# A change to a kernel

A Trainium2 kernel in raw Bass. Each change is traced through the code before it is run; then its result is given, and at the end why.

## The inputs

The reference program's inputs, by name, type and shape:

~~~text
x: float32 [16, 256, 128]
ctx_512: float32 [16, 64, 64]
L0_attn_qkv_w: float32 [128, 384]
L0_attn_qkv_b: float32 [384]
L0_attn_out_w: float32 [128, 128]
L0_attn_out_b: float32 [128]
L0_xattn_Wk: float32 [128, 128]
L0_xattn_bk: float32 [128]
L0_xattn_Wq: float32 [128, 128]
L0_xattn_bq: float32 [128]
L0_xattn_Wv: float32 [128, 128]
L0_xattn_bv: float32 [128]
L0_xattn_Wck: float32 [64, 128]
L0_xattn_bck: float32 [128]
L0_xattn_Wcq: float32 [128, 128]
L0_xattn_bcq: float32 [128]
L0_xattn_Wcv: float32 [64, 128]
L0_xattn_bcv: float32 [128]
L0_xattn_Wp: float32 [128, 128]
L0_xattn_bp: float32 [128]
L0_ffn_gate_w: float32 [128, 4]
L0_ffn_gate_b: float32 [4]
L0_ffn_dp_w1: float32 [128, 64]
L0_ffn_dp_b1: float32 [64]
L0_ffn_dp_w2: float32 [64, 1]
L0_ffn_dp_b2: float32 [1]
L0_ffn_ew1: float32 [4, 128, 256]
L0_ffn_eb1: float32 [4, 256]
L0_ffn_ew2: float32 [4, 256, 128]
L0_ffn_eb2: float32 [4, 128]
L1_attn_Wqkv: float32 [384, 128]
L1_attn_bqkv: float32 [384]
L1_attn_Wgate: float32 [128, 128]
L1_attn_bgate: float32 [128]
L1_attn_Wout: float32 [128, 128]
L1_attn_bout: float32 [128]
L1_attn_pos_bias: float32 [68, 16]
L1_attn_offsets: int32 [68]
L1_xattn_Wq: float32 [128, 128]
L1_xattn_Wkv: float32 [256, 64]
L1_xattn_Wo: float32 [128, 128]
L1_ffn_Wg: float32 [128, 8]
L1_ffn_gamma: float32 [8, 128]
L1_ffn_beta: float32 [8, 128]
L1_ffn_W1: float32 [8, 128, 512]
L1_ffn_b1: float32 [8, 512]
L1_ffn_W2: float32 [8, 512, 128]
L1_ffn_b2: float32 [8, 128]
L2_attn_Wqkv_w: float32 [384, 128]
L2_attn_Wqkv_b: float32 [384]
L2_attn_out_w: float32 [128, 128]
L2_attn_out_b: float32 [128]
L2_xattn_Wq: float32 [128, 128]
L2_xattn_bq: float32 [128]
L2_xattn_Wk: float32 [64, 128]
L2_xattn_bk: float32 [128]
L2_xattn_Wv: float32 [64, 128]
L2_xattn_bv: float32 [128]
L2_xattn_Wo: float32 [128, 128]
L2_xattn_bo: float32 [128]
L2_ffn_g1: float32 [128]
L2_ffn_w_qkv: float32 [128, 384]
L2_ffn_w_o: float32 [128, 128]
L2_ffn_g2: float32 [128]
L2_ffn_w_router: float32 [128, 8]
L2_ffn_w1: float32 [8, 128, 256]
L2_ffn_w2: float32 [8, 256, 128]
L3_attn_w_qkv: float32 [384, 128]
L3_attn_w_proj: float32 [128, 128]
L3_attn_b_proj: float32 [128]
L3_xattn_Wq: float32 [128, 1024]
L3_xattn_Wk: float32 [64, 1024]
L3_xattn_Wv: float32 [64, 1024]
L3_xattn_Wo: float32 [1024, 128]
L3_xattn_bo: float32 [128]
L3_ffn_keys: float32 [16, 128]
L3_ffn_w1: float32 [16, 512, 128]
L3_ffn_b1: float32 [16, 512]
L3_ffn_w2: float32 [16, 128, 512]
L3_ffn_b2: float32 [16, 128]
L3_ffn_rw: float32 [16, 128]
L3_ffn_rb: float32 [16]
~~~

## The kernel

This version passes the check below. Parts that the changes do not touch are left out, as marked.

~~~python
import concourse.bass as bass
from concourse import mybir
from contextlib import ExitStack
import numpy as np
F32 = mybir.dt.float32
BF16 = mybir.dt.bfloat16
I32 = mybir.dt.int32
ALU = mybir.AluOpType
ACT = mybir.ActivationFunctionType
AX = mybir.AxisListType
NCH = 8
START, STOP = 0, 12
RS8 = float(8 ** -0.5)
NEG = -1e30
class Tok:
    def __init__(self, sem=None, val=0):
        self.sem, self.val, self.used = sem, val, False
class Queues:
    def __init__(self, nc, ctx):
        self.nc, self.ctx = nc, ctx
        self.q = {k: [] for k in ("pe", "act", "dve", "pool", "sp")}
        self.nsem = 0
        self.dsems = []
        self.new_phase()
    def sem(self, name):
        self.nsem += 1
        return self.ctx.enter_context(self.nc.semaphore(f"{name}{self.nsem}"))
    def new_phase(self):
        self.sems = {k: self.sem("s_" + k) for k in ("pe", "act", "dve", "pool")}
    def add(self, eng, waits, fn):
        t = Tok(self.sems.get(eng))
# ... lines 32 to 42 left out
    def count(self):
        n = {}
        for eng in ("pe", "act", "dve", "pool"):
            for fn, waits, t in self.q[eng]:
                if t is not None and t.used:
                    n[t.sem.name] = n.get(t.sem.name, 0) + 1
                    t.val = n[t.sem.name]
    def emit(self, eng, e):
        seen = {}
        for fn, waits, t in self.q[eng]:
            need = {}
            for w in waits:
                if seen.get(w.sem.name, 0) < w.val and need.get(w.sem.name, (None, 0))[1] < w.val:
# ... lines 56 to 62 left out
class Slot:
    def __init__(self, ap):
        self.ap, self.rel, self.held = ap, [], False
    def take(self):
        assert not self.held
        self.held = True
        return self.rel
    def free(self, *toks):
        self.held = False
# ... lines 72 to 82 stand in the diff
        Q.dsems.append(self)
    def dma(self, waits, out, in_, eng="sp"):
        self.n += 16
        sem = self.sem
        self.Q.add(eng, waits, lambda e: e.dma_start(out, in_).then_inc(sem, 16)).used = False
# ... lines 88 to 96 stand in the diff
            try:
                next(g)
            except StopIteration:
                live.remove(g)
        t += 1
def program(nc, A, out, stop=12):
    ctx = ExitStack()
    with ctx:
        Q = Queues(nc, ctx)
        def sb(name, shape, dt=F32):
            return ctx.enter_context(nc.sbuf_tensor(name, shape, dt))
        def mm(w, o, l, r, s=True, t=True):
            return Q.add("pe", w, lambda e: e.matmul(o, l, r, start=s, stop=t))
        def tr(w, o, i, idn):
            return Q.add("pe", w, lambda e: e.transpose(o, i, idn))
        def act(w, o, i, f=ACT.Copy, scale=1.0, bias=0.0):
            return Q.add("act", w, lambda e: e.activation(o, i, f, bias=bias, scale=scale))
        def tt(w, o, a, b, op, eng="dve"):
            return Q.add(eng, w, lambda e: e.tensor_tensor(o, a, b, op))
        def ts(w, o, a, s1, s2, op0, op1=None, eng="dve"):
# ... lines 117 to 121 left out
        def red(w, o, i, op):
            return Q.add("dve", w, lambda e: e.tensor_reduce(o, i, axis=AX.X, op=op))
        def cp(w, o, i, eng="dve"):
            return Q.add(eng, w, lambda e: e.tensor_copy(o, i))
        def ms(w, o, v, eng="pool"):
            return Q.add(eng, w, lambda e: e.memset(o, v))
        def rcp(w, o, i):
            return Q.add("dve", w, lambda e: e.reciprocal(o, i))
        X = sb("X", [128, 32, 128])
        XT = sb("XT", [128, 4096])
        xtok = [None] * NCH
        xttok = [None] * NCH
        xtfree = [[] for _ in range(NCH)]
        PS = ctx.enter_context(nc.psum_tensor("ps", [128, 8, 512], F32))
        bank = [Slot(PS[:, i, :]) for i in range(8)]
        class Banks:
            def __init__(self, groups):
                self.groups, self.n = groups, 0
            def take(self):
                g = self.groups[self.n % len(self.groups)]
                self.n += 1
                w = [list(bank[i].take()) for i in g]
                ap = PS[:, g[0]:g[0] + len(g), :]
                class H:
                    pass
                h = H()
                h.ap = ap if len(g) > 1 else PS[:, g[0], :]
                def free(*toks):
                    for i in g:
                        bank[i].free(*toks)
                h.free = free
                return h, w
        MX = Banks([[0], [1]])
        ST = Banks([[2, 3], [4, 5]])
        PV = Banks([[6]])
        PJ = Banks([[7]])
# ... lines 158 to 164 stand in the diff
        mskK = sb("mskK", [128, 128], BF16)
        ones1 = sb("ones1", [1, 128])
        t = s_const.dma(None, idf[:, :], A["c_ident"])
        t = s_const.dma(None, mskQ[:, :].bitcast(F32), A["c_maskq"])
        t = s_const.dma(None, mskK[:, :].bitcast(F32), A["c_maskk"])
        t_c = s_const.dma(None, ones1[:, :], A["c_ones"][0:1, 0:128])
        pmask = sb("pmask", [128, 2])
        t_c = s_const.dma(None, pmask[:, :], A["c_pmask"])
        t_idb = cp(t_c, idb[:, :], idf[:, :])
# ... lines 174 to 181 left out
        VA = [sb(f"VA{i}", [128, 64, 9]) for i in range(2)]
        zt = []
        for i in range(2):
# ... lines 185 to 187 left out
            for par in range(2):
                o1 = ks_one.dma(z, KS[i][96 + 2 * par:98 + 2 * par, 8 * par:8 * par + 8, :].bitcast(F32),
                                A["c_one2"].rearrange("p (a b) -> p a b", a=8))
            zq = ms(None, QS[i][96:128, :, :].bitcast(I32), 0, eng="dve")
            zv = ms(None, VA[i][:, :, 8:9], 1.0, eng="dve")
# ... lines 193 to 198 stand in the diff
        VAr = Ring([Slot(VA[i]) for i in range(2)])
        for i in range(2):
            KSr.slots[i].rel = list(zt[i])
            QSr.slots[i].rel = list(zt[i])
            VAr.slots[i].rel = list(zt[i])
# ... lines 204 to 209 stand in the diff
        GG = ring("GG", 1, [128, 512])
        HH = ring("HH", 3, [128, 3, 512], BF16)
# ... lines 212 to 227 stand in the diff
            hh, wh = HH.take()
            t1 = act([ts_, wh], hh.ap[:, 0, 0:w], src[:, 0:w])
            t2 = tt([ts_, t1], src[:, 0:w], src[:, 0:w], hh.ap[:, 0, 0:w], ALU.subtract, eng="pool")
            t3 = act(t2, hh.ap[:, 1, 0:w], src[:, 0:w])
            t4 = tt([t2, t3], hh.ap[:, 2, 0:w], src[:, 0:w], hh.ap[:, 1, 0:w], ALU.subtract, eng="pool")
            return hh, [t1, t3, t4], t4
        def stack_q(hh, ht, slot, wslot):
            t = None
            for par in range(2):
                for s in range(6):
                    t = slot.ds.dma([ht, wslot], slot.ap[48 * par + 8 * s:48 * par + 8 * s + 8, :, :],
                                    hh.ap[64 * par:64 * par + 64, QSLOT[s], :])
            return t
        def stack_k(hh, ht, slot, wslot):
            t = None
            for par in range(2):
                for s in range(6):
                    t = slot.ds.dma([ht, wslot], slot.ap[48 * par + 8 * s:48 * par + 8 * s + 8, 8 * par:8 * par + 8, :],
                                    hh.ap[64 * par:64 * par + 64, KSLOT[s], :])
            return t
        def project(xt, xtt, W, wt, b, rope):
# ... lines 249 to 262 left out
            pj, wp = PJ.take()
            t3 = mm([wp], pj.ap, W[1], xt)
            bias1 = b[1] if b is not None else 0.0
            t4 = stt([t3, wg], gg.ap[:, :], pj.ap, bias1, rope[1], ALU.add, ALU.mult)
            pj.free(t4)
# ... lines 268 to 285 stand in the diff
                t3 = tr([t2, wp, t_idb], pb[0:32, 128 * qt:128 * qt + 128], mb.ap[:, qt, :], idb[:, :])
            mb.free(t3)
# ... lines 288 to 401 stand in the diff
                t1 = tr([to, wp, t_c], pj.ap[:, 128 * qt:128 * qt + 128], oo.ap[:, qt, :], idf[:, :])
            oo.free(t1)
            t2 = act([t1, wot], ot.ap[:, 256 * bb:256 * bb + 256], pj.ap[:, 0:256])
            pj.free(t2)
            return t2
        EPS = 1e-5
# ... lines 408 to 438 left out
        def transpose_x(c, src, t4):
            pj, wp = PJ.take()
            for i in range(4):
                t5 = tr([t4, wp, t_c], pj.ap[:, 128 * i:128 * i + 128], src[:, i, :], idf[:, :])
            t6 = act([t5, xtfree[c]], XT[:, 512 * c:512 * c + 512], pj.ap)
            pj.free(t6)
            xttok[c] = t6
# ... lines 446 to 458 stand in the diff
                    X[:, 4 * c:4 * c + 4, :], ALU.add)
            pj.free(t2)
            yield
            if keep is not None:
# ... lines 463 to 474 left out
            else:
                yield from xn(c, t4)
            yield
        def values(c, xt, xtt, Wv, wt, bv):
            va, wv = VAr.take()
# ... lines 480 to 542 stand in the diff
            turn = 0
            done = [[], []]
        def load_weights(names):
            Q_ = {}
# ... lines 547 to 564 stand in the diff
            Q_["half"] = half
            return Q_
        def weights_done(wd):
            WL.done[wd["half"]] = ends()
        SELF = [("q0", "wq"), ("q1", "wqs"), ("k0", "wk"), ("k1", "wks"), ("v", "wv"), ("o", "wo"),
# ... lines 570 to 580 left out
        def rope_tables(name, after):
            ds = DSem(Q, "d_rope")
            C, S = BIG[:, 0:512], BIG[:, 512:1024]
# ... lines 584 to 586 left out
        CT = sb("CT", [64, 2048])
        ct_t = DSem(Q, "d_ct").dma(None, CT[:, :], A["ctxT"])
        KC = BIG[:, 0:8192].bitcast(BF16).rearrange("p (a b q k) -> p a b q k", a=8, b=16, q=2)
        VB = BIG[:, 8192:8192 + 2304].rearrange("p (b a k) -> p b a k", b=16, a=8)
        class BigMem:
            free = None
        def cross_setup(Wk, bk, Wv, bv, wt):
# ... lines 594 to 599 left out
            for n in range(2):
# ... lines 601 to 623 left out
                kt = [k1, k2, kone]
            for r in range(4):
                pj, wp = PJ.take()
                for i in range(4):
# ... lines 628 to 642 stand in the diff
                    mx, wx = MX.take()
                    for i in range(4):
                        blk = 4 * half + i
                        t1 = mm([wx, qd, kct], mx.ap[:, 128 * i:128 * i + 128],
                                qs.ap[0:96, blk, 256 * bb + 128 * qt:256 * bb + 128 * qt + 128],
                                KC[0:96, blk, b, :, :].rearrange("p a k -> p (a k)"))
                    t2 = red([t1, wm], m3.ap[:, 8 * half:8 * half + 8, qt],
# ... lines 650 to 662 stand in the diff
                for i in range(4):
                    blk = 4 * half + i
                    t3 = mm([wst, dm], sv[:, i, :], KC[0:100, blk, b, :, :].rearrange("p a k -> p (a k)"),
                            qs.ap[0:100, blk, 256 * bb:256 * bb + 256])
                pt, wpt = PT.take()
                t4 = act([t3, wpt], pt.ap.rearrange("p (a k) -> p a k", a=2), st.ap, ACT.Exp, scale=RS8)
# ... lines 669 to 684 stand in the diff
            yield
            hq, hqt, fr = split3(ff.ap, tf, 512)
            ff.free(fr)
            qd = stack_q(hq, hqt, qs, wq)
# ... lines 689 to 694 stand in the diff
                tot = to_ot(oo, to, ot, wot, bb)
# ... lines 696 to 702 stand in the diff
                rr, wr = RR.take()
                t5 = rms_scale(c, t4, rr, wr, own)
                yield
                pj, wp = PJ.take()
                for i in range(4):
                    t6 = tr([t5, wp], pj.ap[:, 128 * i:128 * i + 128], rr.ap[:, i, :], idf[:, :])
                rr.free(t6)
                t7 = act([t6, xtfree[c], tg], XT[:, 512 * c:512 * c + 512], pj.ap, ACT.Copy, scale=g)
                pj.free(t7)
                xttok[c] = t7
                xtfree[c] = []
            return f
        def rms_scale(c, t4, rr, wr, own=False):
# ... lines 716 to 729 left out
            if on:
                Q.new_phase()
            return on
# ... lines 733 to 765 stand in the diff
        HB = [Slot(BIG[:, 3096 + 2048 * i:3096 + 2048 * i + 2048].rearrange("p (a b) -> p a b", a=4)) for i in range(3)]
        GW = BIG[:, 9240:9752].rearrange("p (t e) -> p t e", e=16)
        GS = [Slot(BIG[:, 9752 + 384 * i:9752 + 384 * i + 384].rearrange("p (a t e) -> p a t e", a=6, t=4))
# ... lines 769 to 957 left out
        if sub(3):
# ... lines 959 to 1045 left out
            k1, td2 = turn(td3, KB)
            td3 = ds.dma([k1], TMP, bass.AP(tb, 16 * 640 + 1, [[1, 128], [640, 16], [1, 256]]))
            k1, kq = turn(td3, QB)
            def gate1(c, bb, oo, to):
# ... lines 1050 to 1061 stand in the diff
                oc.free(k4)
# ... lines 1063 to 1069 stand in the diff
            w = self_weights("L1x", [("ck", "L1x_wck"), ("cv", "L1x_wcv")])
            kct, vbt = cross_setup(w["ck"], None, w["cv"], None, w["t"])
            run_pipeline([cross_attention(c, w, kct, vbt) for c in range(NCH)], CRS_SKEW)
            weights_done(w)
# ... lines 1074 to 1106 left out
            experts(8, 512, "L1f_w1", "L1f_w2", "L1f_b1", ACT.Relu, g, kind="L1", w=w)
            weights_done(w)
        if sub(6):
            w = self_weights("L2a")
# ... lines 1111 to 1117 stand in the diff
        g8 = None
        if START <= 8 < STOP:
            g8 = sb("g8", [128, 2])
            tg8 = DSem(Q, "d_g").dma(None, g8[:, :], A["L2f_g"])
# ... lines 1122 to 1128 left out
        if sub(8):
            if START == 8:
                def first(c):
                    yield from pre8(c, xtok[c])
# ... lines 1133 to 1140 stand in the diff
            g = gates_of(8, w, (w["gw"], None), None, "L2")
            cur, wc = RC.take()
            cand, tmp, cn = (cur.ap[:, 8 * i:8 * i + 8] for i in (1, 2, 3))
            cu = cur.ap[:, 0:8]
# ... lines 1145 to 1252 left out
        if sub(10):
            dw = DSem(Q, "d_w")
            pos = 0
            w = {}
# ... lines 1257 to 1265 stand in the diff
            VB2 = [Slot(BIG[:, 4096 + 2048 * i:6144 + 2048 * i].rearrange("p (a b k) -> p a b k", a=8, b=2)) for i in range(2)]
            R2 = [Slot(BIG[:, 8192 + 256 * i:8448 + 256 * i]) for i in range(2)]
            z = ms(BigMem.free, BIG[:, 0:8192], 0.0, eng="dve")
            for s_ in KB2 + VB2 + R2:
# ... lines 1270 to 1457 left out
    lo = np.float32(big - hi)
    dq = np.where(k[None, :] > k[:, None], 1.0, 0.0)
# ... lines 1460 to 1463 left out
    pos = np.arange(512) % 256
    for name, sgn in (("rope0", 1.0), ("rope2", -1.0)):
        fr = np.float32(10000.0) ** (np.float32(sgn) * np.arange(0, 8, 2, dtype=np.float32) / np.float32(8))
# ... lines 1467 to 1473 left out
    par, d, blk = p // 64, (p // 8) % 8, p % 8
# ... lines 1475 to 1477 left out
    def heads(pre, wq, wk, wv, wo, bq=None, bk=None, bv=None, bo=None, rope=False):
# ... lines 1479 to 1496 left out
    kt = lambda v: v.reshape(v.shape[0], -1, 128, 128).transpose(0, 2, 1, 3).reshape(v.shape[0], 128, -1)
# ... lines 1498 to 1549 left out
~~~

## The check

Each version is built for the chip and then run in the instruction-level simulator with its race detector on. The run must end, and the outputs must be finite and agree with the reference within bounds. A version can fail by a data race, a semaphore race, a deadlock, NaN or inf, wrong values, a read of memory that it has not written, or a refusal by the build. The simulator fills memory that was never written with NaN and refuses most reads of bytes that still belong to an earlier tile. The race detector takes semaphore waits and drains, with what follows from them, as order. Queue order serves between TensorE's matmuls and transposes, except in the row-tile case below; on another engine it does not order a compute instruction's write after an earlier compute instruction's read, whatever the distance. It also counts as data races, when nothing orders them, two engines on one PSUM bank and 32-partition quadrant, reads included; two matmuls from different row tiles of one tiling mode into one bank and quadrant; and two Pool instructions in which different Q7 cores both read or both write the same 16 partitions, the cores being counted from each operand's start partition. A wait on an engine's compute instruction covers its earlier compute instructions. Most reads of SBUF or PSUM bytes last written under another tensor's name are refused, padding included.

## Change 1, to the kernel above

~~~diff
--- before.py
+++ after.py
@@ -72,11 +72,31 @@
         self.rel = list(toks)
 class Ring:
     def __init__(self, slots):
-        self.slots, self.n = slots, 0
+        self.slots, self.n, self.line = slots, 0, []
     def take(self):
         s = self.slots[self.n % len(self.slots)]
         self.n += 1
         return s, list(s.take())
+def free_slot(*rings):
+    me = object()
+    for r in rings:
+        r.line.append(me)
+    while any(r.line[0] is not me or r.slots[r.n % len(r.slots)].held for r in rings):
+        yield
+    for r in rings:
+        r.line.pop(0)
+class Turn:
+    def __init__(self):
+        self.held, self.line = False, []
+    def enter(self):
+        me = object()
+        self.line.append(me)
+        while self.held or self.line[0] is not me:
+            yield
+        self.line.pop(0)
+        self.held = True
+    def leave(self):
+        self.held = False
 class DSem:
     def __init__(self, Q, name):
         self.Q, self.sem, self.n = Q, Q.sem(name), 0
@@ -88,9 +108,10 @@
         t = Tok(self.sem, self.n)
         return t
 def run_pipeline(gens, skew):
+    at = [i * skew for i in range(len(gens))] if isinstance(skew, int) else skew
     live, nxt, t = [], 0, 0
     while live or nxt < len(gens):
-        if nxt < len(gens) and t >= nxt * skew:
+        while nxt < len(gens) and t >= at[nxt]:
             live.append(gens[nxt])
             nxt += 1
         for g in list(live):
@@ -158,7 +179,7 @@
         UP = Banks([[0], [1], [2], [3]])
         DN = Banks([[4], [5]])
         s_const = DSem(Q, "d_const")
-        WB = sb("WB", [128, 5376])
+        WB = sb("WB", [128, 4352])
         idf = sb("idf", [128, 128])
         idb = sb("idb", [128, 128], BF16)
         mskQ = sb("mskQ", [128, 128], BF16)
@@ -193,6 +214,7 @@
             zt.append([z, o1, zq, zv])
         KSr = Ring([Slot(KS[i]) for i in range(2)])
         QSr = Ring([Slot(QS[i]) for i in range(2)])
+        EXPS = Turn()
         QX = Slot(sb("QX", [128, 8, 512], BF16))
         QX.rel = [ms(None, QX.ap[96:128, :, :].bitcast(I32), 0, eng="dve")]
         QX.ds, QX.dm = DSem(Q, "d_qs"), [DSem(Q, "d_qm"), DSem(Q, "d_qm")]
@@ -204,6 +226,7 @@
             KSr.slots[i].ds = DSem(Q, "d_ks")
             QSr.slots[i].ds = DSem(Q, "d_qs")
             QSr.slots[i].dm = [DSem(Q, "d_qm"), DSem(Q, "d_qm")]
+            QSr.slots[i].dq = [DSem(Q, "d_qq"), DSem(Q, "d_qq")]
         def ring(name, n, shape, dt=F32):
             return Ring([Slot(sb(f"{name}{i}", shape, dt)) for i in range(n)])
         FF = ring("FF", 2, [128, 512])
@@ -212,16 +235,18 @@
         M3 = ring("M3", 2, [128, 16, 4])
         MB = ring("MB", 2, [128, 2, 32], BF16)
         MT = ring("MT", 2, [32, 256], BF16)
-        PT = ring("PT", 3, [128, 1024])
+        TV = ring("TV", 1, [128, 512])
+        bank[6].rel = [ms(None, PS[:, 6, :], 0.0, eng="dve")]
+        PT = ring("PT", 4, [128, 1024])
         RC = ring("RC", 2, [128, 32])
         OO = ring("OO", 2, [128, 2, 128])
-        OC = ring("OC", 2, [128, 2, 128])
+        OC = ring("OC", 1, [128, 2, 128])
         OT = ring("OT", 2, [128, 512])
         RR = ring("RR", 2, [128, 4, 128])
         BS = ring("BS", 2, [128, 4, 6])
         MV = ring("MV", 2, [128, 4, 2])
         RSD = ring("RSD", 2, [128, 4])
-        BIG = sb("BIG", [128, 10752])
+        BIG = sb("BIG", [128, 10520])
         QSLOT = (0, 0, 0, 1, 1, 2)
         KSLOT = (0, 1, 2, 0, 1, 0)
         def split3(src, ts_, w):
@@ -268,18 +293,18 @@
             t5 = tt([t2, t4], ff.ap[:, :], ff.ap[:, :], gg.ap[:, :], ALU.add, eng="pool")
             gg.free(t5)
             return ff, t5
-        def shift_rows(m, tm, qslot, bb, order):
-            mb, wm = MB.take()
-            m3 = m.ap[:, :, :]
+        def neg_max(m, tm, mb, wm, order):
             for qt in range(2):
                 if order == "self":
-                    v = m3[:, :, qt:qt + 1].rearrange("p (a b) o -> p a (b o)", a=2)
+                    v = m.ap[:, :, qt:qt + 1].rearrange("p (a b) o -> p a (b o)", a=2)
                 else:
-                    v = m3[:, :, qt:qt + 1].rearrange("p (b a) o -> p a (b o)", a=2)
+                    v = m.ap[:, :, qt:qt + 1].rearrange("p (b a) o -> p a (b o)", a=2)
                 o = mb.ap[:, qt, :].rearrange("p (a s b) -> p a s b", a=2, s=2)
                 t1 = ts([tm, wm], o[:, :, 0, :], v, -1.0, None, ALU.mult)
                 t2 = stt([t1], o[:, :, 1, :], v, -1.0, o[:, :, 0, :], ALU.mult, ALU.subtract)
             m.free(t2)
+            return t2
+        def max_rows(mb, t2):
             pj, wp = PJ.take()
             pb = pj.ap.bitcast(BF16)
             for qt in range(2):
@@ -288,114 +313,148 @@
             mt, wt = MT.take()
             t4 = cp([t3, wt], mt.ap[:, :], pb[0:32, 0:256])
             pj.free(t4)
+            return mt, t4
+        def shift_rows(mb, t2, qslot, bb):
+            mt, t4 = max_rows(mb, t2)
             t5 = qslot.dm[bb].dma([t4], qslot.ap[96:100, :, 256 * bb:256 * bb + 256], mt.ap[:, :])
             mt.free(t5)
             return t5
-        def normalise(pv, tp, oo, wo, order):
+        def normalise(tv, t0, oo, wo, half, order):
+            pj, wp = PJ.take()
+            for qt in range(2):
+                for g in range(2):
+                    t1 = tr([t0, wp, t_c], pj.ap[:, 256 * qt + 128 * g:256 * qt + 128 * g + 128],
+                            tv.ap[:, 256 * g + 128 * qt:256 * g + 128 * qt + 128], idf[:, :])
+            tv.free(t1)
             rc, wr = RC.take()
-            v = pv.ap[:, 0:288].rearrange("p (a k) -> p a k", k=9)
-            t1 = rcp([tp, wr], rc.ap[:, :], v[:, :, 8:9].rearrange("p a o -> p (a o)"))
-            for qt in range(2):
-                o = oo.ap[:, qt, :].rearrange("p (h d b) -> p h d b", h=2, d=8)
-                o = o.rearrange("p h d b -> p h b d") if order == "self" else o.rearrange("p h d b -> p b h d")
-                a = 2 if order == "self" else 8
-                i = v[:, 16 * qt:16 * qt + 16, 0:8].rearrange("p (x y) k -> p x y k", x=a)
-                r = rc.ap[:, 16 * qt:16 * qt + 16].rearrange("p (x y k) -> p x y k", x=a, k=1)
-                r = r.to_broadcast([128, a, 16 // a, 8])
-                t2 = tt([t1, wo], o, i, r, ALU.mult)
-            pv.free(t2)
-            rc.free(t2)
-            return t2
-        def self_scores(qs, qt_, ks, kt_, va, vt, mode, bias, pt_rope, bb, res):
+            v = pj.ap.rearrange("p (q b k) -> p q b k", q=2, b=8)
+            pars = (half,) if order == "self" else (0, 1)
+            for i, par in enumerate(pars):
+                o = 0 if order == "self" else 9 * par
+                r = rc.ap[:, 16 * i:16 * i + 16].rearrange("p (q b o) -> p q b o", q=2, o=1)
+                t2 = rcp([t1, wr], r, v[:, :, :, o + 8:o + 9])
+                out_ = oo.ap.rearrange("p q (h d b) -> p q h b d", h=2, d=8)[:, :, par]
+                t3 = tt([t2, wo], out_, v[:, :, :, o:o + 8], r.to_broadcast([128, 2, 8, 8]), ALU.mult)
+            pj.free(t3)
+            rc.free(t3)
+            return t3
+        def max_pass(qs, qd, ks, kd, mode, bias, bb, res):
             causal = mode in ("causal", "bias")
+            yield from free_slot(M3)
             m3, wm = M3.take()
             for hh in range(16):
                 blk = hh % 8
                 mx, wx = MX.take()
                 q0 = qs.ap[0:96, blk, 256 * bb:256 * bb + 256]
                 k0 = ks.ap[0:96, hh, 256 * bb:256 * bb + 256]
-                lasts = mode == "none"
                 if causal:
                     parts = [(0, 0, 128), (1, 128, 256)]
                 else:
                     parts = [(0, 0, 256), (1, 256, 256)]
                 for qt, o, n in parts:
-                    mm([wx, qt_, kt_], mx.ap[:, o:o + n], q0[:, 128 * qt:128 * qt + 128], k0[:, 0:n], t=lasts)
+                    t1 = mm([wx, qd, kd], mx.ap[:, o:o + n], q0[:, 128 * qt:128 * qt + 128], k0[:, 0:n], t=mode == "none")
                     if mode == "bias":
-                        off = 256 - n
-                        t1 = mm([bias[2]], mx.ap[:, o:o + n], idb[:, :], bias[0][:, hh, off:off + n], s=False)
+                        t1 = mm([bias[2]], mx.ap[:, o:o + n], idb[:, :], bias[0][:, hh, 256 - n:256], s=False)
                     elif mode == "causal":
                         t1 = mm([t_c, t_idb], mx.ap[:, o + n - 128:o + n], idb[:, :], mskQ[:, :], s=False)
+                    elif mode == "add" and qt == 0:
+                        t1 = mm([bias[4], t_idb], mx.ap[:, o:o + 256], idb[:, :], bias[0][:, 0:256], s=False)
                     elif mode == "add":
-                        if qt == 0:
-                            t1 = mm([bias[4], t_idb], mx.ap[:, o:o + 256], idb[:, :], bias[0][:, 0:256], s=False)
-                        else:
-                            t1 = mm([bias[4], t_idb], mx.ap[:, o + 128:o + 256], idb[:, :], bias[0][:, 0:128], s=False)
-                    else:
-                        t1 = None
-                last = Q.q["pe"][-1][2]
+                        t1 = mm([bias[4], t_idb], mx.ap[:, o + 128:o + 256], idb[:, :], bias[0][:, 0:128], s=False)
                 if causal:
-                    t2 = red([last, wm], m3.ap[:, hh, 0:3], mx.ap[:, 0:384].rearrange("p (a k) -> p a k", a=3), ALU.max)
+                    t2 = red([t1, wm], m3.ap[:, hh, 0:3], mx.ap[:, 0:384].rearrange("p (a k) -> p a k", a=3), ALU.max)
                 else:
-                    t2 = red([last, wm], m3.ap[:, hh, 0:2], mx.ap.rearrange("p (a k) -> p a k", a=2), ALU.max)
+                    t2 = red([t1, wm], m3.ap[:, hh, 0:2], mx.ap.rearrange("p (a k) -> p a k", a=2), ALU.max)
                 mx.free(t2)
-                yield
+                if hh % 2:
+                    yield
             if causal:
                 t2 = tt([t2], m3.ap[:, :, 1], m3.ap[:, :, 1], m3.ap[:, :, 2], ALU.max)
-            ds = shift_rows(m3, t2, qs, bb, "self")
-            yield
-            yield
-            yield
-            pv, wv = PV.take()
-            pvv = pv.ap[:, 0:288].rearrange("p (q h k) -> p q h k", q=2, h=16)
-            for hp in range(8):
-                st, wst = ST.take()
-                pt, wpt = PT.take()
-                for par in range(2):
-                    hh, blk = 8 * par + hp, hp
-                    q1 = qs.ap[0:100, blk, 256 * bb:256 * bb + 256]
-                    k1 = ks.ap[0:100, hh, 256 * bb:256 * bb + 256]
-                    s_ = st.ap[:, par, :]
-                    done = mode == "none"
-                    mm([wst, ds], s_[:, 0:256], k1[:, 0:128], q1, t=done)
-                    if mode == "bias":
-                        mm([bias[3]], s_[:, 0:256], idf[:, :], bias[1][:, hh, 0:256], s=False)
-                    elif mode == "causal":
-                        mm(None, s_[:, 0:128], idb[:, :], mskK[:, :], s=False)
-                    elif mode == "add":
-                        mm([bias[4]], s_[:, 0:128], idb[:, :], bias[1], s=False, t=False)
-                        mm([bias[4]], s_[:, 0:128], idb[:, :], bias[2], s=False, t=True)
-                    if causal:
-                        mm(None, s_[:, 256:384], k1[:, 128:256], q1[:, 128:256], t=False)
+            mb, wm = MB.take()
+            t2 = neg_max(m3, t2, mb, wm, "self")
+            yield
+            res.append(shift_rows(mb, t2, qs, bb))
+        def exp_pass(qs, ks, va, vt, mode, bias, bb, ds, res):
+            causal = mode in ("causal", "bias")
+            n = 384 if causal else 512
+            done = mode == "none"
+            yield from EXPS.enter()
+            yield from free_slot(OO)
+            oo, wo = OO.take()
+            behind = []
+            pv = wv = None
+            for s4 in range(4):
+                for s2 in range(2):
+                    st, wst = ST.take()
+                    for i in range(2):
+                        hh = 4 * s4 + 2 * s2 + i
+                        q1 = qs.ap[0:100, hh % 8, 256 * bb:256 * bb + 256]
+                        k1 = ks.ap[0:100, hh, 256 * bb:256 * bb + 256]
+                        s_ = st.ap[:, i, :]
+                        mm([wst, ds], s_[:, 0:256], k1[:, 0:128], q1, t=done)
                         if mode == "bias":
-                            t3 = mm(None, s_[:, 256:384], idf[:, :], bias[1][:, hh, 0:128], s=False)
+                            mm([bias[3]], s_[:, 0:256], idf[:, :], bias[1][:, hh, 0:256], s=False)
+                        elif mode == "causal":
+                            mm(None, s_[:, 0:128], idb[:, :], mskK[:, :], s=False)
+                        elif mode == "add":
+                            mm([bias[4]], s_[:, 0:128], idb[:, :], bias[1], s=False, t=False)
+                            mm([bias[4]], s_[:, 0:128], idb[:, :], bias[2], s=False, t=True)
+                        if causal:
+                            mm(None, s_[:, 256:384], k1[:, 128:256], q1[:, 128:256], t=False)
+                            if mode == "bias":
+                                t3 = mm(None, s_[:, 256:384], idf[:, :], bias[1][:, hh, 0:128], s=False)
+                            else:
+                                t3 = mm(None, s_[:, 256:384], idb[:, :], mskK[:, :], s=False)
                         else:
-                            t3 = mm(None, s_[:, 256:384], idb[:, :], mskK[:, :], s=False)
-                    else:
-                        t3 = mm(None, s_[:, 256:512], k1[:, 128:256], q1, t=done)
-                        if mode == "add":
-                            mm(None, s_[:, 256:512], idb[:, :], bias[5], s=False, t=False)
-                            t3 = mm(None, s_[:, 256:512], idb[:, :], bias[6], s=False, t=True)
-                n = 384 if causal else 512
-                pp = pt.ap[:, 0:2 * n].rearrange("p (a k) -> p a k", a=2)
-                t4 = act([t3, wpt], pp, st.ap[:, :, 0:n], ACT.Exp, scale=RS8)
-                st.free(t4)
-                yield
-                for par in range(2):
-                    hh = 8 * par + hp
-                    if causal:
-                        seq = [(0, 0, 0, True, True), (1, 0, 128, True, False), (1, 1, 256, False, True)]
-                    else:
-                        seq = [(0, 0, 0, True, False), (0, 1, 256, False, True),
-                               (1, 0, 128, True, False), (1, 1, 384, False, True)]
-                    for qt, kt, o, s, e in seq:
-                        t5 = mm([t4, wv, vt], pvv[:, qt, hh, :], pp[:, par, o:o + 128],
-                                va.ap[:, (2 * bb + kt) * 16 + hh, :], s=s, t=e)
-                pt.free(t5)
-            oo, wo = OO.take()
-            t6 = normalise(pv, t5, oo, wo, "self")
+                            t3 = mm(None, s_[:, 256:512], k1[:, 128:256], q1, t=done)
+                            if mode == "add":
+                                mm(None, s_[:, 256:512], idb[:, :], bias[5], s=False, t=False)
+                                t3 = mm(None, s_[:, 256:512], idb[:, :], bias[6], s=False, t=True)
+                    pt, wpt = PT.take()
+                    pp = pt.ap[:, 0:2 * n].rearrange("p (a k) -> p a k", a=2)
+                    t4 = act([t3, wpt], pp, st.ap[:, :, 0:n], ACT.Exp, scale=RS8)
+                    st.free(t4)
+                    behind.append((t4, pt, pp))
+                    if s2 == 1 or s4 == 0:
+                        yield
+                        continue
+                    (ta, pa, va_), (tb, pb_, vb_) = behind[0], behind[1]
+                    behind = behind[2:]
+                    pv, wv, t5 = four(s4 - 1, pv, wv, (ta, tb), (va_, vb_), va, vt, bb, causal)
+                    pa.free(t5)
+                    pb_.free(t5)
+                    yield
+                    if s4 == 2:
+                        tv, wtv = TV.take()
+                        t6 = act([t5, wtv], tv.ap[:, :], pv.ap)
+                        pv.free(t6)
+                        t6 = normalise(tv, t6, oo, wo, 0, "self")
+                        pv = None
+            (ta, pa, va_), (tb, pb_, vb_) = behind
+            yield
+            pv, wv, t5 = four(3, pv, wv, (ta, tb), (va_, vb_), va, vt, bb, causal)
+            pa.free(t5)
+            pb_.free(t5)
+            tv, wtv = TV.take()
+            t6 = act([t5, wtv], tv.ap[:, :], pv.ap)
+            pv.free(t6)
+            EXPS.leave()
+            yield
+            t6 = normalise(tv, t6, oo, wo, 1, "self")
             res.append((oo, t6, t5))
-            yield
+        def four(s4, pv, wv, ts_, ps_, va, vt, bb, causal):
+            if pv is None:
+                pv, wv = PV.take()
+            g = s4 % 2
+            for kt in range(2):
+                for j in range(4):
+                    hh = 4 * s4 + j
+                    lo = 128 if kt == 1 and causal else 0
+                    o = 256 if kt == 1 else 0
+                    t5 = mm([ts_, wv, vt], pv.ap[32 * j:32 * j + 9, 256 * g + lo:256 * g + 256],
+                            va.ap[:, (2 * bb + kt) * 16 + hh, :], ps_[j // 2][:, j % 2, o:o + 256 - lo],
+                            s=kt == 0, t=kt == 1)
+            return pv, wv, t5
         def to_ot(oo, to, ot, wot, bb):
             pj, wp = PJ.take()
             for qt in range(2):
@@ -446,13 +505,16 @@
             xtfree[c] = []
             return t5
         def out_proj(c, ot, tot, Wo, wt, bo, readers, last=False, xn=None, keep=None):
+            if bo is not None:
+                x = X[:, 4 * c:4 * c + 4, :]
+                if keep is None:
+                    xtok[c] = tt([xtok[c], wt], x, x, bo.rearrange("p (o k) -> p o k", o=1).to_broadcast([128, 4, 128]),
+                                 ALU.add, eng="pool")
             pj, wp = PJ.take()
             t1 = None
             for i in range(4):
                 o = pj.ap[:, 128 * i:128 * i + 128]
-                t1 = mm([wp, tot, wt], o, ot.ap[:, 128 * i:128 * i + 128], Wo, t=bo is None)
-                if bo is not None:
-                    t1 = mm([t_c], o, ones1[:, :], bo, s=False)
+                t1 = mm([wp, tot, wt], o, ot.ap[:, 128 * i:128 * i + 128], Wo)
             ot.free(t1)
             rr, wr = RR.take()
             t2 = tt([t1, wr, xtok[c]], rr.ap[:, :, :], pj.ap.rearrange("p (a b) -> p a b", a=4),
@@ -480,63 +542,98 @@
             pj, wp = PJ.take()
             for i in range(4):
                 o = pj.ap[:, 128 * i:128 * i + 128]
-                t1 = mm([wp, xtt, wt], o, xt[:, 128 * i:128 * i + 128], Wv, t=bv is None)
-                if bv is not None:
-                    t1 = mm([t_c], o, ones1[:, :], bv, s=False)
-            t2 = act([t1, wv], va.ap[:, :, 0:8], pj.ap.rearrange("p (a k) -> p a k", k=8))
+                t1 = mm([wp, xtt, wt], o, xt[:, 128 * i:128 * i + 128], Wv)
+            if bv is not None:
+                for i in range(4):
+                    t2 = tt([t1, wv], va.ap[:, 16 * i:16 * i + 16, 0:8],
+                            pj.ap[:, 128 * i:128 * i + 128].rearrange("p (a k) -> p a k", k=8),
+                            bv.rearrange("p (a k) -> p a k", k=8), ALU.add)
+            else:
+                t2 = act([t1, wv], va.ap[:, :, 0:8], pj.ap.rearrange("p (a k) -> p a k", k=8))
             pj.free(t2)
             return va, t2, t1
-        def self_attention(c, Wd, mode, rope=None, bias=None, reps=1, gate=None, cross=None, last=False, xn=None, keep=None):
+        def stack_q_half(hh, ht, slot, wslot, bb):
+            for par in range(2):
+                for s in range(6):
+                    t = slot.dq[bb].dma([ht, wslot], slot.ap[48 * par + 8 * s:48 * par + 8 * s + 8, :, 256 * bb:256 * bb + 256],
+                                        hh.ap[64 * par:64 * par + 64, QSLOT[s], 0:256])
+            return t
+        def self_attention(c, bb, S, Wd, mode, rope=None, bias=None, reps=1, gate=None, cross=None, xn=None, keep=None):
+            S = S.setdefault(c, {})
             xt, xtt = XT[:, 512 * c:512 * c + 512], xttok[c]
             wt = Wd["t"]
-            rp = None
-            if rope is not None:
-                rp = rope
-            qs, wq = QSr.take()
-            ks, wk = KSr.take()
-            ff, tf = project(xt, xtt, Wd["q"], wt, Wd["qb"], rp)
-            yield
-            hq, hqt, fr = split3(ff.ap, tf, 512)
-            ff.free(fr)
-            yield
-            qd = stack_q(hq, hqt, qs, wq)
-            hq.free(qd)
-            ff, tf = project(xt, xtt, Wd["k"], wt, Wd["kb"], rp)
-            yield
-            hk, hkt, fr = split3(ff.ap, tf, 512)
-            ff.free(fr)
-            yield
-            kd = stack_k(hk, hkt, ks, wk)
-            hk.free(kd)
-            va, vt, rd = values(c, xt, xtt, Wd["v"], wt, Wd["vb"])
-            yield
-            yield
-            yield
+            if bb == 0:
+                yield from free_slot(QSr, KSr, VAr)
+                S["qs"], wq = QSr.take()
+                S["ks"], wk = KSr.take()
+                xtt = xttok[c]
+                ff, tf = project(xt, xtt, Wd["q"], wt, Wd["qb"], rope)
+                yield
+                hq, hqt, fr = split3(ff.ap, tf, 512)
+                ff.free(fr)
+                yield
+                S["qd"] = stack_q(hq, hqt, S["qs"], wq)
+                hq.free(S["qd"])
+                ff, tf = project(xt, xtt, Wd["k"], wt, Wd["kb"], rope)
+                yield
+                hk, hkt, fr = split3(ff.ap, tf, 512)
+                ff.free(fr)
+                yield
+                S["kd"] = stack_k(hk, hkt, S["ks"], wk)
+                hk.free(S["kd"])
+                yield from free_slot(VAr)
+                S["va"], S["vt"], S["rd"] = values(c, xt, xtt, Wd["v"], wt, Wd["vb"])
+                for _ in range(8):
+                    yield
+                yield from free_slot(OT)
+                S["ot"], S["wot"] = OT.take()
+                S["tot"], S["tpv"] = [None, None], [None, None]
+            while "tot" not in S:
+                yield
+            qs, ks, qd = S["qs"], S["ks"], S["qd"]
             for rep in range(reps):
-                ot, wot = OT.take()
-                for bb in range(2):
-                    res = []
-                    yield from self_scores(qs, qd, ks, kd, va, vt, mode, bias, None, bb, res)
-                    oo, to, tpv = res[0]
-                    if cross is not None:
-                        oc, tc = yield from cross(c, bb)
-                        to = tt([to, tc], oo.ap[:, :, :], oo.ap[:, :, :], oc.ap[:, :, :], ALU.add, eng="pool")
-                        oc.free(to)
-                    if gate is not None:
-                        to, rd = yield from gate(c, bb, oo, to)
-                    tot = to_ot(oo, to, ot, wot, bb)
+                res = []
+                yield from max_pass(qs, qd, ks, S["kd"], mode, bias, bb, res)
+                for _ in range(3):
                     yield
+                yield from exp_pass(qs, ks, S["va"], S["vt"], mode, bias, bb, res[0], res)
+                oo, to, tpv = res[1]
+                if cross is not None:
+                    while ("oc", bb) not in S:
+                        yield
+                    oc, tc = S["oc", bb]
+                    to = tt([to, tc], oo.ap[:, :, :], oo.ap[:, :, :], oc.ap[:, :, :], ALU.add, eng="pool")
+                    oc.free(to)
+                if gate is not None:
+                    to, S["rd"] = yield from gate(c, bb, oo, to)
+                yield
+                S["tot"][bb] = to_ot(oo, to, S["ot"], S["wot"], bb)
+                S["tpv"][bb] = tpv
+                yield
                 if rep < reps - 1:
-                    hq, hqt, fr = split3(ot.ap, tot, 512)
-                    ot.free(fr)
-                    qd = stack_q(hq, hqt, qs, [tpv])
+                    hq, hqt, fr = split3(S["ot"].ap[:, 256 * bb:256 * bb + 256], S["tot"][bb], 256)
+                    qd = stack_q_half(hq, hqt, qs, [tpv], bb)
+                    S["wot"] = [S["wot"], fr]
                     hq.free(qd)
-                    yield
-                    yield
+                    for _ in range(GAP3):
+                        yield
+            if bb == 0:
+                return
+            tpv, tot = S["tpv"], S["tot"]
             qs.free(tpv)
             ks.free(tpv)
-            va.free(tpv)
-            yield from out_proj(c, ot, tot, Wd["o"], wt, Wd["ob"], [rd, tpv], xn=xn, keep=keep)
+            S["va"].free(tpv)
+            yield from out_proj(c, S["ot"], tot, Wd["o"], wt, Wd["ob"], [S["rd"], S.get("xrd"), tpv], xn=xn, keep=keep)
+        def attend(skew, w, mode, **kw):
+            S = {}
+            units = [(c, bb) for c in range(NCH) for bb in range(2)]
+            if isinstance(skew, int):
+                skew = [u * skew + (12 if u % 2 else 0) for u in range(16)]
+            order = sorted(range(16), key=lambda u: skew[u])
+            gens = [(self_attention(*units[u], S, w, mode, **kw), skew[u]) for u in order]
+            if "cross" in kw:
+                gens = [g for i, u in enumerate(order) for g in ((kw["cross"](*units[u], S), skew[u]), gens[i])]
+            run_pipeline([g for g, _ in gens], [t for _, t in gens])
         def ends(*engs):
             return [Q.q[k][-1][2] for k in (engs or ("pe", "act", "dve", "pool"))]
         class WL:
@@ -547,18 +644,20 @@
             ds = DSem(Q, "d_w")
             half = WL.turn % 2
             WL.turn += 1
-            base = half * 2688
+            base = half * 2176
             pos = base
             t = None
             w = WL.done[half]
             for key, name in names:
                 ap = A[name]
+                if key in ("vb", "ob", "cvb") or name == "L1a_bg":
+                    ap = ap[0, :].partition_broadcast(128)
                 k, n = ap.shape
                 dst = WB[0:k, pos:pos + n]
                 if ap.dtype != F32:
                     ap = ap.bitcast(F32)
                 pos += n
-                assert pos <= base + 2688, name
+                assert pos <= base + 2176, name
                 Q_[key] = dst
                 t = ds.dma(w, dst, ap)
             Q_["t"] = t
@@ -628,15 +727,20 @@
                     b = 4 * r + i
                     l = CT[:, 128 * b:128 * b + 128]
                     o = pj.ap[:, 128 * i:128 * i + 128]
-                    t1 = mm([wp, ct_t, wt], o, l, Wv, t=bv is None)
-                    if bv is not None:
-                        t1 = mm([t_c], o, ones1[:, :], bv, s=False)
+                    t1 = mm([wp, ct_t, wt], o, l, Wv)
                 v = pj.ap.rearrange("p (i q k) -> p i q k", i=4, q=16)
-                t2 = act([t1, z2], VB[0:64, 4 * r:4 * r + 4, :, 0:8], v[0:64, :, 0:8, :])
-                t3 = act([t1, z2], VB[64:128, 4 * r:4 * r + 4, :, 9:17], v[64:128, :, 8:16, :])
+                if bv is None:
+                    t2 = act([t1, z2], VB[0:64, 4 * r:4 * r + 4, :, 0:8], v[0:64, :, 0:8, :])
+                    t3 = act([t1, z2], VB[64:128, 4 * r:4 * r + 4, :, 9:17], v[64:128, :, 8:16, :])
+                else:
+                    b3 = bv.rearrange("p (q k) -> p q k", k=8)
+                    for i in range(4):
+                        t2 = tt([t1, z2], VB[0:64, 4 * r + i, :, 0:8], v[0:64, i, 0:8, :], b3[0:64, 0:8], ALU.add)
+                        t3 = tt([t1, z2], VB[64:128, 4 * r + i, :, 9:17], v[64:128, i, 8:16, :], b3[64:128, 8:16], ALU.add)
                 pj.free(t2, t3)
             return kt, [t2, t3, v1, v2]
         def cross_scores(qs, qd, kct, vbt, b, bb):
+            yield from free_slot(M3)
             m3, wm = M3.take()
             for qt in range(2):
                 for half in range(2):
@@ -650,13 +754,17 @@
                              mx.ap.rearrange("p (a k) -> p a k", a=8), ALU.max)
                     mx.free(t2)
                 yield
-            dm = shift_rows(m3, t2, qs, bb, "cross")
-            yield
-            yield
-            yield
-            yield
+            mb, wmb = MB.take()
+            t2 = neg_max(m3, t2, mb, wmb, "cross")
+            yield
+            dm = shift_rows(mb, t2, qs, bb)
+            yield
+            yield
+            yield
+            yield from free_slot(OC)
+            oo, wo = OC.take()
+            yield from EXPS.enter()
             pv, wv = PV.take()
-            pvv = pv.ap[:, 0:288].rearrange("p (q h k) -> p q h k", q=2, h=8)
             for half in range(2):
                 st, wst = ST.take()
                 sv = st.ap.rearrange("p a (b k) -> p (a b) k", b=2)
@@ -669,16 +777,21 @@
                 st.free(t4)
                 yield
                 for i in range(4):
-                    for qt in range(2):
-                        t5 = mm([t4, wv, vbt], pvv[:, qt, 4 * half + i, :],
-                                pt.ap[:, 256 * i + 128 * qt:256 * i + 128 * qt + 128], VB[:, b, 4 * half + i, :])
+                    t5 = mm([t4, wv, vbt], pv.ap[32 * i:32 * i + 18, 256 * half:256 * half + 256],
+                            VB[:, b, 4 * half + i, :], pt.ap[:, 256 * i:256 * i + 256])
                 pt.free(t5)
-            oo, wo = OC.take()
-            t6 = normalise(pv, t5, oo, wo, "cross")
+            tv, wtv = TV.take()
+            t6 = act([t5, wtv], tv.ap[:, :], pv.ap)
+            pv.free(t6)
+            EXPS.leave()
+            yield
+            t6 = normalise(tv, t6, oo, wo, 0, "cross")
             yield
             return oo, t6, t5
         def cross_attention(c, Wd, kct, vbt, xn=None):
-            xt, xtt = XT[:, 512 * c:512 * c + 512], xttok[c]
+            xt = XT[:, 512 * c:512 * c + 512]
+            yield from free_slot(QSr)
+            xtt = xttok[c]
             qs, wq = QSr.take()
             ff, tf = project(xt, xtt, Wd["q"], Wd["t"], Wd["qb"], None)
             rd = Q.q["pe"][-1][2]
@@ -689,6 +802,7 @@
             hq.free(qd)
             for _ in range(4):
                 yield
+            yield from free_slot(OT)
             ot, wot = OT.take()
             for bb in range(2):
                 oo, to, tpv = yield from cross_scores(qs, qd, kct, vbt, 2 * c + bb, bb)
@@ -696,7 +810,9 @@
                 yield
             qs.free(tpv)
             yield from out_proj(c, ot, tot, Wd["o"], Wd["t"], Wd["ob"], [rd], xn=xn)
-        ATT_SKEW = 40
+        ATT_SKEW = 11
+        GAP3 = 8
+        REP4 = 110
         CRS_SKEW = 14
         def rms_input(g, tg):
             def f(c, t4, own=False):
@@ -733,33 +849,35 @@
         if sub(0):
             w = self_weights("L0a")
             rope = rope_tables("rope0", None)
-            run_pipeline([self_attention(c, w, "none", rope=rope) for c in range(NCH)], ATT_SKEW)
+            attend(ATT_SKEW, w, "none", rope=rope)
             weights_done(w)
             BigMem.free = ends("dve")
         if sub(1):
             w = self_weights("L0x", [("cq", "L0x_wcq"), ("ck", "L0x_wck"), ("cv", "L0x_wcv"),
                                      ("cqb", "L0x_bcq"), ("ckb", "L0x_bck"), ("cvb", "L0x_bcv")])
             kct, vbt = cross_setup(w["ck"], w["ckb"], w["cv"], w["cvb"], w["t"])
-            class CrossQ:
-                cur = {}
-            def cross0(c, bb):
+            QXr = Ring([QX])
+            def cross_unit(c, bb, S):
+                S = S.setdefault(c, {})
                 if bb == 0:
-                    xt = XT[:, 512 * c:512 * c + 512]
-                    wq = list(QX.take())
-                    ff, tf = project(xt, xttok[c], (w["cq"],), w["t"], (w["cqb"],), None)
+                    yield from free_slot(QXr)
+                    qx, wq = QXr.take()
+                    ff, tf = project(XT[:, 512 * c:512 * c + 512], xttok[c], (w["cq"],), w["t"], (w["cqb"],), None)
+                    S["xrd"] = Q.q["pe"][-1][2]
                     yield
                     hq, hqt, fr = split3(ff.ap, tf, 512)
                     ff.free(fr)
-                    qd = stack_q(hq, hqt, QX, wq)
-                    hq.free(qd)
-                    CrossQ.cur[c] = qd
+                    S["xqd"] = stack_q(hq, hqt, qx, wq)
+                    hq.free(S["xqd"])
                     for _ in range(4):
                         yield
-                oc, tc, tpv = yield from cross_scores(QX, CrossQ.cur[c], kct, vbt, 2 * c + bb, bb)
+                while "xqd" not in S:
+                    yield
+                oc, tc, tpv = yield from cross_scores(QX, S["xqd"], kct, vbt, 2 * c + bb, bb)
+                S["oc", bb] = (oc, tc)
                 if bb == 1:
                     QX.free(tpv)
-                return oc, tc
-            run_pipeline([self_attention(c, w, "causal", cross=cross0) for c in range(NCH)], 66)
+            attend(13, w, "causal", cross=cross_unit)
             weights_done(w)
             BigMem.free = ends("pe")
         WE = [BIG[:, 1032 * i:1032 * i + 1028] for i in range(3)]
@@ -1050,12 +1168,13 @@
                 xt = XT[:, 512 * c + 256 * bb:512 * c + 256 * bb + 256]
                 pj, wp = PJ.take()
                 for i in range(2):
-                    mm([wp], pj.ap[:, 128 * i:128 * i + 128], xt[:, 128 * i:128 * i + 128], w["g"], t=False)
-                    k1 = mm(None, pj.ap[:, 128 * i:128 * i + 128], ones1[:, :], w["gb"], s=False)
+                    k1 = mm([wp], pj.ap[:, 128 * i:128 * i + 128], xt[:, 128 * i:128 * i + 128], w["g"])
                 oc, wo = OC.take()
-                o2 = oc.ap.rearrange("p a b -> p (a b)")
-                k2 = act([k1, wo], o2, pj.ap[:, 0:256], ACT.Exp, scale=-1.0)
+                o2 = oc.ap[:, :, :].rearrange("p a b -> p (a b)")
+                k2 = tt([k1, wo], oc.ap[:, :, :], pj.ap[:, 0:256].rearrange("p (a b) -> p a b", a=2),
+                        w["gb"].rearrange("p (o k) -> p o k", o=1).to_broadcast([128, 2, 128]), ALU.add)
                 pj.free(k2)
+                k2 = act(k2, o2, o2, ACT.Exp, scale=-1.0)
                 k3 = ts(k2, o2, o2, 1.0, None, ALU.add)
                 k3 = rcp(k3, o2, o2)
                 k4 = tt([k3, to], oo.ap[:, :, :], oo.ap[:, :, :], oc.ap[:, :, :], ALU.mult, eng="pool")
@@ -1063,7 +1182,7 @@
                 yield
                 return k4, k1
             bias = (QB, KB, kq, td2)
-            run_pipeline([self_attention(c, w, "bias", bias=bias, gate=gate1) for c in range(NCH)], ATT_SKEW)
+            attend(ATT_SKEW, w, "bias", bias=bias, gate=gate1)
             weights_done(w)
             BigMem.free = ends("pe")
         if sub(4):
@@ -1111,7 +1230,7 @@
             MM = BIG[:, 0:512].bitcast(BF16)
             dm = DSem(Q, "d_mask").dma(BigMem.free, BIG[:, 0:512], A["c_addm"])
             bias = (MM[:, 0:256], MM[:, 256:384], MM[:, 384:512], None, dm, MM[:, 512:768], MM[:, 768:1024])
-            run_pipeline([self_attention(c, w, "add", bias=bias, reps=3) for c in range(NCH)], 110)
+            attend([8 * (u % 4) + (12 if u % 2 else 0) + REP4 * (u // 4) for u in range(16)], w, "add", bias=bias, reps=3)
             weights_done(w)
             BigMem.free = ends("pe")
         pre8 = None
@@ -1133,8 +1252,7 @@
                 run_pipeline([first(c) for c in range(NCH)], 2)
             w = self_weights("L2f")
             rope = rope_tables("rope2", BigMem.free)
-            run_pipeline([self_attention(c, w, "causal", rope=rope, keep=rms_input(g8[:, 1:2], tg8)) for c in range(NCH)],
-                         ATT_SKEW)
+            attend(ATT_SKEW, w, "causal", rope=rope, keep=rms_input(g8[:, 1:2], tg8))
             weights_done(w)
             BigMem.free = ends("pe", "dve")
             w = load_weights([("gw", "L2f_gw"), ("tri", "c_tri"), ("triu", "c_triu"), ("one", "c_ones128")])
@@ -1257,9 +1375,13 @@
             for key, name in (("q", "L3x_wq"), ("k", "L3x_wk"), ("v", "L3x_wv"), ("o", "L3x_wo"), ("sel", "c_sel"),
                               ("ob64", "c_ob64"), ("bo", "L3x_bo")):
                 k_, n_ = A[name].shape
+                if key == "sel":
+                    w[key] = BIG[0:k_, 8704:8704 + n_]
+                    wtk = dw.dma([WL.done, BigMem.free], w[key], A[name])
+                    continue
                 w[key] = WB[0:k_, pos:pos + n_]
                 pos += n_
-                assert pos <= 5376
+                assert pos <= 4352
                 wtk = dw.dma(WL.done, w[key], A[name])
             sel = w["sel"].bitcast(BF16)
             KB2 = [Slot(BIG[:, 2048 * i:2048 * i + 2048].rearrange("p (a b k) -> p a b k", a=8, b=2)) for i in range(2)]
~~~

### Trace

1. Inventory, in diff order.
- `Ring.line`, `free_slot` and `Turn` are new: build-time coroutine queues.
- `run_pipeline` takes a list of start times and may start several generators per tick.
- WB goes 5376→4352; `EXPS`, `dq` semaphores and TV (one slot) are new.
- Bank 6 is memset once by DVE. PT goes 3→4, OC 2→1, BIG 10752→10520.
- `shift_rows` splits into `neg_max` / `max_rows` / DMA.
- `normalise` now transposes TV into bank 7.
- `self_scores` becomes `max_pass`, `exp_pass` and `four`. P·V is turned round: V stationary, 9 output rows at partitions 32j of bank 6.
- `out_proj`, `values`, `cross_setup` and `gate1` take biases as broadcast tiles, not rank-1 matmuls.
- Attention is split into (c, bb) units with `attend`; the cross part is its own generator.
- Weight halves are 2176 wide, and L3's `sel` moves to BIG.

2. Space. WB −4096 B, OC −1024, BIG −928, TV +2048, PT +4096: +96 B per partition. The total cannot be formed from the printed lines. BIG's printed top user is GS, 9752+2·384 = 10520 if it has two slots, exactly the new size. L3's R2 ends at 8192+512 = 8704, where `sel` begins; its width is not printed. A half holds eight or so 128-wide weights plus broadcast biases. A bias [1,128] already used 128 columns, so `n` is unchanged. The full name lists are left out.

3. `four`. Output is `pv.ap[32*j:32*j+9, 256*g+lo:...]`, lhsT [128,9], rhs [128,256]. For j=3 the output starts at partition 96, which the Trainium skill's tensor-engine page permits as a column tile. K is 128, so row tiles never differ. Are accumulation bits safe? In quadrant j, s4=0: kt=0 with start clears the bank's bits in that quadrant and writes columns 0:256; kt=1 adds. s4=1 then clears again and works at 256:512, after s4=0's sum is finished. Data is not cleared. Causal kt=1 has lo=128, o=256, rhs 256:384, out columns 128:256: this matches the score layout.

4. Does the ACT copy of all of `pv.ap` read unwritten rows 9..31 of each quadrant? The PSUM page says an inactive row's data stays untouched. `bank[6].rel = [ms(None, PS[:, 6, :], 0.0, eng="dve")]` gives zeros before the first `PV.take`. Cross leaves finite numbers in rows 9..17. The ACT copy of all of `pv.ap` therefore reads no unwritten row and no NaN. It is the same tensor name, `ps`.

5. Indices of `normalise`. Transposes go to 256·qt+128·g; partition 32j+k becomes column 32j+k, so b = 4g+j. Self: half 0 is heads 0..7, `par` = 0. Cross: blk = 4·half+i, with columns 0:9 and 9:18 of VB. Reciprocal reads o+8, i.e. 8 or 17, the ones columns. `out_` has three free dims; only `v` comes from PSUM. `rcp` then `tt([t2, wo])` has its wait.

6. Pipeline of `exp_pass`. s4=0 leaves two PTs. s4=1,s2=0 takes a third, `four(0)` frees two. s4=2,s2=0: `four(1)`, then evict and `pv=None`. s4=3,s2=0: `four(2)` takes PV with g=0. After the loop comes `four(3)`. At most three PTs are held out of four. PV is held over yields, but under EXPS for self and cross alike. TV is taken under EXPS and freed one yield after `EXPS.leave()`. The quickest next taker is cross, which yields twice before its `TV.take`, so the assert is not met.

7. Could free_slot and EXPS wait in a circle in L0x? Self holds EXPS while waiting for OO; OO slots are held by self units waiting for `("oc", bb)`; cross needs EXPS. It takes two self units ahead of their cross. Starts are 0, 25, 26, 51, 52. Cross 0 reaches EXPS near 11, self 0 near 24, out about 34. Cross 1 gets OC near 35, self 1 runs to 47. QX frees near 38, cross 2 arrives near 50, self 2 near 50. Self 3 arrives at 63, cross 3 passes by 75. Self 4 and cross 4 arrive near 76, self 5 near 90. Self 6 arrives near 102. Later, self 8 runs 128–137, cross 8 139–142, self 10 arrives near 154. The third self never overtakes the cross by that margin. QX and `"xqd"` keep cross units in order.

8. `S["tot"][0]` is read by bb=1. Does bb=0 always finish first? Both wait in EXPS first-come order, and bb=0 enters `max_pass` first; each exp takes about nine ticks while bb=0 needs two or three after leaving. It holds with reps=3 too. MB is taken when M3 is released and held one tick; M3 has two slots and a refill needs eight ticks in `max_pass` and two in `cross_scores`, so a third MB holder does not appear.

9. Repeats. `stack_q_half` waits `[ht, [tpv]]`; PE order puts this rep's max and exp reads of that half before tpv. The `dq[bb]` set of 12 completes before the next is issued, since PE waited on it and the next waits on tpv. `S["wot"]` gains `fr`, the Pool op that waited for both ACT reads. The `dm` DMA waits t4, which waits for a transpose issued after the earlier exp matmuls.

10. Bias in `out_proj`: Pool writes X in place after `[xtok[c], wt]`. Who still reads X? The PE transposes to XT; in `self_attention` and `cross_attention` Pool's split ops for this chunk already followed project, XT copy and those transposes. The DVE add then waits the new `xtok[c]`. With `keep` set, the bias is dropped; that matters only if L2f has an output bias. `self_weights` and L2f's parameters are left out. The L2f layer carries RMS scaling and rope, and nothing printed gives it a bias.

11. `values` and `cross_setup`: DVE adds PSUM with one SBUF tile, outputs starting at 0 or 64 with b3 likewise, shapes [128,16,8] and [64,8,8]. The weight DMA is covered through t1, whose matmul waited for wt. The last token covers earlier DVE writes. `gate1` waits k1, then k2 for Exp in place. XT release includes `S.get("xrd")`, so cross projection's read is covered. Tuple and None flattening lies in left-out lines of `add`.

12. Weighing. No certain fault was found. Residual risks: the dropped bias under `keep`, hidden L3 users of OC or of `bo`, slack in SBUF, and the L0x wait circle. The riskiest new access is the full-bank read of bank 6, closed by the `bank[6].rel` memset. The forecast is a pass.

Verdict before the run: it passes the check (chance of passing: 79 in 100).

### Result

The version failed with a semaphore race.

~~~text
SemaphoreRace: PE (I-5022) waits for semaphore $110 d_qm11 >= 80, which can be met by SP (I-60831) (incremented it to 80) and also by SP (I-60848) (incremented it to 96): on hardware the wait may pass after either.
~~~

## Trying a fix

The PE wait counts the fifth DMA (80) on `d_qm11`; nothing orders the sixth (96) after that wait. Names carry a counter: `s_` 1-4, `d_const` 5, then likely `ks_one`; `QSr`'s `d_qm` start no lower than 12, so this is `QX.dm`, chunks 4 and 5. `cross_unit` sets `S["xqd"]`, then bb=0 yields four times. A bb=1 unit already waiting there enters `cross_scores` at once, takes the only OC first and runs `QX.free(tpv)`, while bb=0, its `dm[0]` DMA issued, still queues for OC. Chunk 5 refills QX and issues `dm[0]` again before chunk 4's score matmuls are queued. Moving cross into separate units with this flag did it; step 7's claim of order fails. One repair is to keep bb=0 first. Publishing `"xqd"` after the yields does so at the source, and also keeps `tot[0]` ahead of `out_proj`.

~~~diff
--- before.py
+++ after.py
@@ -868,8 +868,9 @@
                     hq, hqt, fr = split3(ff.ap, tf, 512)
                     ff.free(fr)
-                    S["xqd"] = stack_q(hq, hqt, qx, wq)
-                    hq.free(S["xqd"])
+                    xqd = stack_q(hq, hqt, qx, wq)
+                    hq.free(xqd)
                     for _ in range(4):
                         yield
+                    S["xqd"] = xqd
                 while "xqd" not in S:
                     yield
~~~

The bb=0 generator joins the M3 line in the tick that publishes `"xqd"`, with no yield in between. Both halves then yield alike, and bb=0 reaches OC first; bb=1 frees QX only afterwards. No memory or semaphore is added. Two cross halves may now hold both MB slots together, but a third holder needs a fresh M3 and two ticks. Shifted timing near EXPS, OO and TV, and faults in later layers hidden so far, remain the risk. Chance of passing: 77 in 100.

The patched version passed the check.

With `"xqd"` published after the yields the message is gone. The patch adds no wait: it changes the order in which instructions are queued, so that bb=0's reads of `QX` stand in PE's queue ahead of the `tpv` that releases it. The patched version was not run on a chip. It gives up a lead of up to four scheduling ticks for a waiting bb=1 unit. That the slot is `QX` rested on a guess at `ks_one` in left-out lines; the pass supports it. That `tot[0]` had come late was not tested apart.

## Why change 1 failed

For a wait for at least a count on a semaphore that DMAs raise by 16 each, a further increment is safe only if it is ordered after the wait, or after the increments that the wait counted. Here the later DMA waits, through DVE's copy, for transposes that stand in PE's queue ahead of the wait, so it is not ordered after the wait. The message shows that nothing orders it after the increment to 80 either.

Before the change `cross0` ran inside one generator per chunk, bb=0 and then bb=1, so the token that released `QX` covered both halves.

A chip is likely harmed too: chunk 5's `stack_q` waits only for bb=1's `tpv` and may overwrite the q rows chunk 4 still reads (not run).

The trace in hindsight. Step 7 went wrong at "QX and `"xqd"` keep cross units in order". It relied on start times, 26c for bb=0 and 26c+25 for bb=1, and its trace by hand gave rounded ticks for a few units only.

Yet EXPS is held about nine ticks by each of two self units plus two short cross holds, close to the 26-tick cadence, and, while bb=0 stays first, QX is handed on only after both cross units have had their turn in that queue. No printed line bounds the delay, so bb=1 can be waiting when `xqd` appears. Reading the producer against `while "xqd" not in S` would have shown the overtaking, and `QX.free(tpv)` with one token its cost.

Step 8's answer, that bb=0 finishes first, is false for L0x. A self unit also waits for its own `("oc", bb)`, so when cross bb=1 takes OC first, self bb=1 can reach `out_proj` while `S["tot"][0]` is still None and half of `ot` has not been written for this chunk. Step 9 checked reuse of `dm` only within repeats. The lines that skip the bias under `keep`, a residual risk of steps 10 and 12, are also in the patched version, and its outputs agreed with the reference, so they were not a fault that this check can see.

To carry over. When one sequential generator is split into units that share a slot, and the last unit frees it with only its own token, check, with the start times assumed late, that the earlier unit cannot be overtaken, or that the slot is freed only after the last uses of both units.
